# A change to a kernel

A Trainium2 kernel in raw Bass. Each change is traced through the code before it is run; then its result is given, and at the end why.

## The inputs

From the reference program:

~~~python
kernel_name = 'mk_cond_resid_d1_seqx_r4_3d6235'
_drawn_inputs = setup_inputs
def setup_inputs(seed: int=0):
    np.random.seed(seed)
    _w = jnp.asarray
    def _rec_inputs():
        import jax
        import jax.numpy as jnp
        _rk = jax.random.key(seed)
        x = -0.000125 + 0.9999 * jax.random.normal(jax.random.fold_in(_rk, 1), (64, 64, 1024), jnp.float32)
        _lenS = 64 - jax.random.randint(jax.random.fold_in(_rk, 7), (64,), 0, max(1, 64 // 4) + 1, jnp.int32)
        _lenS2 = 64 - jax.random.randint(jax.random.fold_in(_rk, 8), (64,), 0, max(1, 64 // 4) + 1, jnp.int32)
        itok_B_3_7 = jax.random.randint(jax.random.fold_in(_rk, 11), (64,), 3, 8, jnp.int32)
        return (x, itok_B_3_7)
    x, itok_B_3_7 = _rec_inputs()
    def _L0_cond_setup():
        import jax, jax.numpy as jnp
        import numpy as np
        RANK = 16
        ALPHA = 16.0
        SCALING = ALPHA / RANK
        N_ADAPTERS = 8
        IN_F = 1024
        OUT_F = 1024
        BATCH = 4
        SEQ = 512
        key = jax.random.key(seed)
        kx, ka, kb, ki = jax.random.split(key, 4)
        x = jax.random.normal(kx, (BATCH, SEQ, IN_F), dtype=jnp.float32)
        A = jax.random.normal(ka, (N_ADAPTERS, OUT_F, RANK), dtype=jnp.float32) * 0.02
        B = jax.random.normal(kb, (N_ADAPTERS, RANK, IN_F), dtype=jnp.float32) * 0.02
        adapter_ids = jax.random.randint(ki, (BATCH,), 0, N_ADAPTERS, dtype=jnp.int32)
        return {'x': x, 'A': A, 'B': B, 'adapter_ids': adapter_ids}
    _L0_cond_all = _L0_cond_setup()
    _L0_cond_in = {k: v for k, v in _L0_cond_all.items() if k in ('A', 'B')}
    del _L0_cond_all
    return {'x': x, 'itok_B_3_7': itok_B_3_7, 'L0_cond_A': _L0_cond_in['A'], 'L0_cond_B': _L0_cond_in['B']}
def setup_inputs(seed=0):
    import zlib
    import numpy as np
    out = dict(_drawn_inputs(seed))
    spreads = {}
    factors = {}
    for name, (base, spread) in spreads.items():
        noise = np.random.default_rng([zlib.crc32(name.encode()), seed]).standard_normal(out[name].shape)
        drawn = base * np.exp(spread * noise) if base else spread * noise
        out[name] = jnp.asarray(drawn.astype(out[name].dtype))
    for name, factor in factors.items():
        out[name] = (out[name] * factor).astype(out[name].dtype)
    return out
~~~

## The kernel

This version passes the check below.

~~~python
from contextlib import ExitStack
import numpy as np
import concourse.bass as bass
from concourse import mybir
def lora_kernel(nc: bass.Bass, x: bass.AP, ids: bass.AP, a_in: bass.AP, b_in: bass.AP, out: bass.AP):
    F32, F32R, I32 = mybir.dt.float32, mybir.dt.float32r, mybir.dt.int32
    ALU = mybir.AluOpType
    SEQS, SEQ, D = x.shape
    ADAPTERS, RANK, _ = b_in.shape
    P = 128
    CHUNKS = D // P
    PER_TILE = P // SEQ
    DUO_SEQS = 2 * PER_TILE
    DUOS = SEQS // DUO_SEQS
    TILES = 2 * DUOS
    BANK = 512
    HALF = CHUNKS // 2
    HALVES = D // BANK
    J = BANK // P
    QUAD = 2 * RANK
    K_UP = 4 * RANK
    UNITS = 4
    B_UNITS = 2
    A_BANKS = 5
    A_BANK_OF = (0, 1, 2, 3, 4, 0, 1, 2)
    A_BY_ACT = (1, 3)
    A_BY_DVE = (0, 2, 4, 5, 6, 7)
    B_HOME, A_HOME, PARTS_HOME, TURNED_HOME = TILES - 1, TILES - 2, TILES - 4, TILES - 6
    B_OWN = CHUNKS * RANK
    WARM_UPS = 21
    SQUARE = 2 * RANK
    PAIRS = ADAPTERS // 2
    PER_ROW = BANK // SQUARE
    SPLITS = 2
    PER_SPLIT = PAIRS // SPLITS
    rows = x.rearrange("s t d -> (s t) d").rearrange("(n p) d -> p n d", p=P)
    out_rows = out.rearrange("s t d -> (s t) d").rearrange("(n p) d -> p n d", p=P)
    LOADS = [(t, t + 1) for t in range(4)] + [(t, t + 2) for t in range(4, 10, 2)]
    LOADS += [(t, t + 4) for t in range(10, 30, 4)] + [(30, TILES)]
    STORES_BY_ACT = {4: (0, 4), 7: (4, 8), 10: (8, 12)}
    STORES = [(12, 18), (18, 22), (22, 24), (24, 26)] + [(t, t + 1) for t in range(26, TILES)]
    LOAD_OF = {tile: n for n, (first, end) in enumerate(LOADS) for tile in range(first, end)}
    ctx = ExitStack()
    with ctx:
        def sb(name, shape, dt=F32):
            return ctx.enter_context(nc.sbuf_tensor(name, shape, dt))
        def pb(name, shape):
            return ctx.enter_context(nc.psum_tensor(name, shape, F32))
        def sem(name):
            return ctx.enter_context(nc.semaphore(name))
        x_all = sb("x_all", [P, TILES, D])
        id_row = sb("id_row", [1, SEQS], I32)
        b_table = sb("b_table", [P, ADAPTERS * B_OWN])
        a_table = sb("a_table", [P, ADAPTERS * BANK], F32R)
        ident = sb("ident", [P, P])
        twice = sb("twice", [P, P], F32R)
        x_t = [sb(f"x_t{i}", [P, CHUNKS, 2, P]) for i in range(2)]
        b_duo = [sb(f"b_duo{i}", [P, DUO_SEQS, CHUNKS, QUAD]) for i in range(2)]
        bx_parts = [sb(f"bx_parts{i}", [P, DUO_SEQS, P], F32R) for i in range(2)]
        a_duo = [sb(f"a_duo{i}", [P, DUO_SEQS, BANK], F32R) for i in range(2)]
        b_nat = x_all[:, B_HOME, :]
        a_nat = x_all[:, A_HOME, :]
        a_parts = x_all[:, PARTS_HOME:A_HOME, :].rearrange("p n d -> p (n d)")
        a_turned = x_all[:, TURNED_HOME:PARTS_HOME, :].rearrange("p n d -> p (n d)")
        a_rounded = a_duo[1]
        t_bank = [pb(f"t_bank{i}", [P, BANK]) for i in range(2)]
        bx_bank = [pb(f"bx_bank{i}", [P, BANK]) for i in range(2)]
        y_banks = [pb(f"y_banks{i}", [P, D]) for i in range(2)]
        ids_loaded = sem("ids_loaded")
        a_loaded = sem("a_loaded")
        b_loaded = sem("b_loaded")
        x_loaded = [sem(f"x_loaded{n}") for n in range(len(LOADS))]
        stored = sem("stored")
        ident_steps = sem("ident_steps")
        parts_zeroed = sem("parts_zeroed")
        twice_zeroed = sem("twice_zeroed")
        twice_filled = sem("twice_filled")
        a_high_done = sem("a_high_done")
        a_rest_done = sem("a_rest_done")
        a_turned_done = sem("a_turned_done")
        a_rounded_done = sem("a_rounded_done")
        t_filled = sem("t_filled")
        t_copied = sem("t_copied")
        a_filled = sem("a_filled")
        a_copied_act = sem("a_copied_act")
        a_copied_dve = sem("a_copied_dve")
        a_gathered = sem("a_gathered")
        b_gathered = sem("b_gathered")
        bx_done = sem("bx_done")
        high_done = sem("high_done")
        rest_done = sem("rest_done")
        parts_done = sem("parts_done")
        y_filled = sem("y_filled")
        y_drained = sem("y_drained")
        sum_filled = sem("sum_filled")
        sum_copied = sem("sum_copied")
        block = ctx.enter_context(nc.Block())
        def a_bank(a):
            n = A_BANK_OF[a]
            if n == A_BANKS - 1:
                return bx_bank[1][:, :]
            return y_banks[n % 2][:, n // 2 * BANK:(n // 2 + 1) * BANK]
        def a_raw(split):
            size = PER_SPLIT * PER_ROW * RANK
            return a_nat[:, split * size:(split + 1) * size].rearrange("p (l r) -> p l r", r=RANK)
        def a_part(split, part):
            size = PER_SPLIT * BANK
            return (a_parts[:, split * size:(split + 1) * size]
                    .rearrange("p (l t r) -> p l t r", t=2, r=RANK)[:, :, part, :])
        def a_columns(a):
            return a_table[:, a * BANK:(a + 1) * BANK].rearrange("k (i m) -> k i m", i=SQUARE)
        def a_filled_columns(a):
            return a_bank(a).rearrange("k (m i) -> k i m", i=SQUARE)
        def own_tokens(duo, first_row, end_row):
            blocks = (bx_parts[duo % 2][first_row:end_row, :, :]
                      .rearrange("k (t s) (b n) -> k t (s b) n", t=2, b=PER_TILE))
            return blocks[:, :, 0::PER_TILE + 1, :]
        @block.sync
        def _(sp):
            sp.dma_start(a_nat.rearrange("p (j w) -> p j w", j=PAIRS),
                         a_in.rearrange("a (b m) r -> (a b) (m r)", m=PER_ROW).rearrange("(j p) w -> p j w", j=PAIRS)
                         ).then_inc(a_loaded, 16)
            for n, (first, end) in enumerate(LOADS):
                if end > TURNED_HOME:
                    sp.wait_ge(t_filled, B_UNITS)
                    sp.wait_ge(a_rounded_done, PAIRS)
                sp.dma_start(x_all[:, first:end, :], rows[:, first:end, :]).then_inc(x_loaded[n], 16)
            for first, end in STORES:
                if end <= TILES - 3:
                    sp.wait_ge(y_drained, end)
                elif end == TILES - 2:
                    sp.wait_ge(sum_copied, HALVES)
                else:
                    sp.wait_ge(y_drained, first)
                if end == TILES:
                    sp.wait_ge(sum_copied, HALVES + 1)
                sp.dma_start(out_rows[:, first:end, :], x_all[:, first:end, :]).then_inc(stored, 16)
            sp.wait_ge(stored, 16 * (len(STORES) + len(STORES_BY_ACT)))
        @block.gpsimd
        def _(pool):
            nc.gpsimd.memset(ident[:, :], 0.0).then_inc(ident_steps, 1)
            pool.wait_ge(ident_steps, 1)
            nc.gpsimd.affine_select(out=ident[:, :], in_=ident[:, :], compare_op=ALU.not_equal, fill=1.0,
                                    base=0, pattern=[[-1, P]], channel_multiplier=1).then_inc(ident_steps, 1)
            for i in range(2):
                nc.gpsimd.memset(bx_parts[i][:, :, :].bitcast(F32), 0.0).then_inc(parts_zeroed, 1)
            nc.gpsimd.memset(twice[:, :].bitcast(F32), 0.0).then_inc(twice_zeroed, 1)
            pool.wait_ge(ids_loaded, 16)
            def adapters_of(duo):
                return nc.values_load_multi_w_load_instructions(
                    id_row[0:1, duo * DUO_SEQS:(duo + 1) * DUO_SEQS], engines=[pool.engine],
                    min_val=0, max_val=ADAPTERS - 1,
                    skip_runtime_bounds_check_because="the ids are indices of the adapters")[1]
            def round_a(j):
                pool.wait_ge(a_turned_done, j + 1)
                nc.gpsimd.tensor_copy(a_rounded[:, j, :], a_turned[:, j * BANK:(j + 1) * BANK]
                                      ).then_inc(a_rounded_done, 1)
            def gather_b(duo, adapters):
                if duo >= 2:
                    pool.wait_ge(bx_done, duo - 1)
                for k in range(DUO_SEQS):
                    last = nc.gpsimd.tensor_copy(b_duo[duo % 2][:, k, :, :].rearrange("p c (e r) -> p c e r", e=2),
                                                 b_table[:, bass.ds(adapters[k] * B_OWN, B_OWN)]
                                                 .rearrange("p (c r) -> p c r", c=CHUNKS).unsqueeze(2)
                                                 .to_broadcast([P, CHUNKS, 2, RANK]))
                last.then_inc(b_gathered, 1)
            def gather_a(duo, adapters):
                if duo >= 2:
                    pool.wait_ge(y_filled, 2 * (duo - 1))
                for k in range(DUO_SEQS):
                    last = nc.gpsimd.tensor_copy(a_duo[duo % 2][:, k, :],
                                                 a_table[:, bass.ds(adapters[k] * BANK, BANK)])
                last.then_inc(a_gathered, 1)
            here = adapters_of(0)
            for j in range(PAIRS):
                round_a(j)
                if j == PAIRS // 2 - 1:
                    pool.wait_ge(t_copied, B_UNITS)
                    gather_b(0, here)
            for duo in range(DUOS):
                if duo + 1 < DUOS:
                    after = adapters_of(duo + 1)
                    gather_b(duo + 1, after)
                if duo == 0:
                    pool.wait_ge(a_copied_act, len(A_BY_ACT))
                    pool.wait_ge(a_copied_dve, len(A_BY_DVE))
                gather_a(duo, here)
                here = after
        @block.tensor
        def _(pe):
            pe.wait_ge(ident_steps, 2)
            for _ in range(WARM_UPS):
                nc.tensor.transpose(t_bank[0][:, 0:P], ident[:, :], ident[:, :])
            pe.wait_ge(b_loaded, 16)
            for unit in range(B_UNITS):
                for c in range(HALF):
                    last = nc.tensor.transpose(bx_bank[unit][:, c * P:(c + 1) * P],
                                               b_nat[:, (unit * HALF + c) * P:(unit * HALF + c + 1) * P], ident[:, :])
                last.then_inc(t_filled, 1)
            def a_pair(j):
                pe.wait_ge(a_rounded_done, j + 1)
                if j == 0:
                    pe.wait_ge(twice_filled, PAIRS)
                for e in range(2):
                    before = A_BANK_OF[2 * j + e] if 2 * j + e >= A_BANKS else None
                    if before in A_BY_ACT:
                        pe.wait_ge(a_copied_act, A_BY_ACT.index(before) + 1)
                    if before in A_BY_DVE:
                        pe.wait_ge(a_copied_dve, A_BY_DVE.index(before) + 1)
                    half = slice(e * K_UP, (e + 1) * K_UP)
                    last = nc.tensor.matmul(a_bank(2 * j + e), twice[half, :], a_rounded[half, j, :],
                                            start=True, stop=True)
                last.then_inc(a_filled, 1)
            def transpose_unit(duo, unit):
                tile, half = unit // 2, unit % 2
                load = LOAD_OF[2 * duo + tile]
                if unit == 0 or half == 0 and load > LOAD_OF[2 * duo]:
                    pe.wait_ge(x_loaded[load], 16)
                if duo or unit >= 2:
                    pe.wait_ge(t_copied, B_UNITS + UNITS * duo + unit - 1)
                for c in range(HALF):
                    at = (half * HALF + c) * P
                    last = nc.tensor.transpose(t_bank[unit % 2][:, c * P:(c + 1) * P],
                                               x_all[:, 2 * duo + tile, at:at + P], ident[:, :])
                last.then_inc(t_filled, 1)
            def down(duo, first, end):
                if first == 0:
                    pe.wait_ge(b_gathered, duo + 1)
                    if duo == 1:
                        pe.wait_ge(a_copied_dve, A_BY_DVE.index(A_BANKS - 1) + 1)
                pe.wait_ge(t_copied, B_UNITS + UNITS * duo + (3 if end <= HALF else 4))
                for c in range(first, end):
                    for k in range(DUO_SEQS):
                        tile, s = k // PER_TILE, k % PER_TILE
                        last = nc.tensor.matmul(bx_bank[duo % 2][k * QUAD:(k + 1) * QUAD, 0:SEQ],
                                                b_duo[duo % 2][:, k, c, :],
                                                x_t[duo % 2][:, c, tile, s * SEQ:(s + 1) * SEQ],
                                                start=(c == 0), stop=(c == CHUNKS - 1))
                if end == CHUNKS:
                    last.then_inc(bx_done, 1)
            def up(duo):
                pe.wait_ge(a_gathered, duo + 1)
                pe.wait_ge(parts_done, duo + 1)
                for tile in range(2):
                    if duo == 0:
                        pe.wait_ge(a_copied_act, len(A_BY_ACT))
                        pe.wait_ge(a_copied_dve, len(A_BY_DVE))
                    else:
                        pe.wait_ge(y_drained, 2 * (duo - 1) + tile + 1)
                    for s in range(PER_TILE):
                        for h in range(HALVES):
                            ranks = slice(h * K_UP, (h + 1) * K_UP)
                            k = tile * PER_TILE + s
                            last = nc.tensor.matmul(y_banks[tile][:, h * BANK:(h + 1) * BANK],
                                                    bx_parts[duo % 2][ranks, k, :], a_duo[duo % 2][ranks, k, :],
                                                    start=(s == 0), stop=(s == PER_TILE - 1))
                    last.then_inc(y_filled, 1)
            transpose_unit(0, 0)
            transpose_unit(0, 1)
            transpose_unit(0, 2)
            transpose_unit(0, 3)
            a_pair(0)
            a_pair(1)
            for duo in range(DUOS):
                if duo + 1 < DUOS:
                    transpose_unit(duo + 1, 0)
                    transpose_unit(duo + 1, 1)
                down(duo, 0, HALF)
                if duo == 0:
                    a_pair(2)
                    a_pair(3)
                if duo + 1 < DUOS:
                    transpose_unit(duo + 1, 2)
                    transpose_unit(duo + 1, 3)
                down(duo, HALF, CHUNKS)
                if 0 < duo < DUOS - 1:
                    up(duo - 1)
            def product(bank, duo, k, h, start, stop):
                ranks = slice(h * K_UP, (h + 1) * K_UP)
                return nc.tensor.matmul(bank, bx_parts[duo % 2][ranks, k, :], a_duo[duo % 2][ranks, k, :],
                                        start=start, stop=stop)
            def x_into(bank, tile, h):
                nc.tensor.matmul(bank, ident[:, :], x_all[:, tile, :][:, h * BANK:(h + 1) * BANK],
                                 start=True, stop=False)
            before, end = DUOS - 2, DUOS - 1
            for h in range(HALVES):
                x_into(t_bank[h][:, :], TILES - 3, h)
            pe.wait_ge(a_gathered, before + 1)
            pe.wait_ge(parts_done, before + 1)
            pe.wait_ge(y_drained, 2 * before - 1)
            for s in range(PER_TILE):
                for h in range(HALVES):
                    last = product(y_banks[0][:, h * BANK:(h + 1) * BANK], before, s, h, s == 0, s == PER_TILE - 1)
            last.then_inc(y_filled, 1)
            for s in range(PER_TILE):
                for h in range(HALVES):
                    last = product(t_bank[h][:, :], before, PER_TILE + s, h, False, s == PER_TILE - 1)
            last.then_inc(sum_filled, 1)
            pe.wait_ge(a_gathered, end + 1)
            pe.wait_ge(parts_done, end + 1)
            pe.wait_ge(y_drained, 2 * before)
            for s in range(PER_TILE):
                for h in range(HALVES):
                    last = product(y_banks[1][:, h * BANK:(h + 1) * BANK], end, s, h, s == 0, s == PER_TILE - 1)
            last.then_inc(y_filled, 1)
            pe.wait_ge(y_drained, 2 * before + 1)
            for s in range(PER_TILE):
                last = product(y_banks[0][:, 0:BANK], end, PER_TILE + s, 0, s == 0, s == PER_TILE - 1)
            last.then_inc(y_filled, 1)
            x_into(bx_bank[before % 2][:, :], TILES - 1, 1)
            for s in range(PER_TILE):
                last = product(bx_bank[before % 2][:, :], end, PER_TILE + s, 1, False, s == PER_TILE - 1)
            last.then_inc(sum_filled, 1)
        @block.scalar
        def _(act):
            act.dma_start(b_nat, b_in.rearrange("a r i -> (a r) i")).then_inc(b_loaded, 16)
            act.dma_start(id_row[:, :], ids.rearrange("(o s) -> o s", o=1)).then_inc(ids_loaded, 16)
            def double_parts(duo):
                act.wait_ge(rest_done, duo + 1)
                nc.scalar.copy(own_tokens(duo, K_UP, 2 * K_UP),
                               own_tokens(duo, 0, K_UP)).then_inc(parts_done, 1)
            act.wait_ge(a_loaded, 16)
            for split in range(SPLITS):
                nc.scalar.copy(a_part(split, 0).bitcast(F32R), a_raw(split)).then_inc(a_high_done, 1)
            for unit in range(B_UNITS):
                act.wait_ge(t_filled, unit + 1)
                nc.scalar.copy(
                    b_table[:, :].rearrange("p (a c r) -> p c a r", a=ADAPTERS, c=CHUNKS)
                    [:, unit * HALF:(unit + 1) * HALF],
                    bx_bank[unit][:, :].rearrange("p (c a r) -> p c a r", c=HALF, a=ADAPTERS)).then_inc(t_copied, 1)
            def copy_x(duo, unit):
                tile, half = unit // 2, unit % 2
                act.wait_ge(t_filled, B_UNITS + UNITS * duo + unit + 1)
                nc.scalar.copy(x_t[duo % 2][:, half * HALF:(half + 1) * HALF, tile, :],
                               t_bank[unit % 2][:, :].rearrange("p (c n) -> p c n", c=HALF)).then_inc(t_copied, 1)
            def copy_a(a):
                act.wait_ge(a_filled, a // 2 + 1)
                nc.scalar.copy(a_columns(a), a_filled_columns(a)).then_inc(a_copied_act, 1)
            def split_high(duo):
                act.wait_ge(bx_done, duo + 1)
                if duo < 2:
                    act.wait_ge(parts_zeroed, duo + 1)
                else:
                    act.wait_ge(y_filled, 2 * (duo - 1))
                for k in range(DUO_SEQS):
                    s = k % PER_TILE
                    last = nc.scalar.copy(bx_parts[duo % 2][0:QUAD, k, s * SEQ:(s + 1) * SEQ],
                                          bx_bank[duo % 2][k * QUAD:(k + 1) * QUAD, 0:SEQ])
                last.then_inc(high_done, 1)
            for unit in range(UNITS):
                copy_x(0, unit)
            copy_a(A_BY_ACT[0])
            for duo in range(DUOS):
                if duo in STORES_BY_ACT:
                    first, end = STORES_BY_ACT[duo]
                    act.wait_ge(y_drained, end)
                    act.dma_start(out_rows[:, first:end, :], x_all[:, first:end, :]).then_inc(stored, 16)
                if duo + 1 < DUOS:
                    copy_x(duo + 1, 0)
                    copy_x(duo + 1, 1)
                if duo == 0:
                    copy_a(A_BY_ACT[1])
                if duo == DUOS - 1:
                    split_high(duo)
                if duo:
                    double_parts(duo - 1)
                if duo + 1 < DUOS:
                    copy_x(duo + 1, 2)
                    copy_x(duo + 1, 3)
                if duo + 1 < DUOS:
                    split_high(duo)
            double_parts(DUOS - 1)
            act.wait_ge(sum_filled, 1)
            for h in range(HALVES):
                nc.scalar.copy(x_all[:, TILES - 3, :][:, h * BANK:(h + 1) * BANK],
                               t_bank[h][:, :]).then_inc(sum_copied, 1)
            act.wait_ge(sum_filled, 2)
            nc.scalar.copy(x_all[:, TILES - 1, :][:, BANK:D],
                           bx_bank[(DUOS - 2) % 2][:, :]).then_inc(sum_copied, 1)
        @block.vector
        def _(dve):
            for half in range(HALVES):
                dve.wait_ge(twice_zeroed, 1)
                dve.wait_ge(ident_steps, 2)
                for e in range(2):
                    quad = slice((2 * e + half) * SQUARE, (2 * e + half + 1) * SQUARE)
                    nc.vector.tensor_copy(twice[quad, half * K_UP:(half + 1) * K_UP].rearrange("p (e k) -> p e k", e=2),
                                          ident[quad, quad].unsqueeze(1).to_broadcast([SQUARE, 2, SQUARE])
                                          ).then_inc(twice_filled, 1)
            for split in range(SPLITS):
                dve.wait_ge(a_high_done, split + 1)
                nc.vector.tensor_tensor(a_part(split, 1).bitcast(F32R), a_raw(split), a_part(split, 0),
                                        ALU.subtract).then_inc(a_rest_done, 1)
                dve.wait_ge(a_rest_done, split + 1)
                for j in range(split * PER_SPLIT, (split + 1) * PER_SPLIT):
                    columns = slice(j * BANK, (j + 1) * BANK)
                    nc.vector.transpose(a_turned[:, columns], a_parts[:, columns]).then_inc(a_turned_done, 1)
            for a in A_BY_DVE:
                dve.wait_ge(a_filled, a // 2 + 1)
                nc.vector.tensor_copy(a_columns(a), a_filled_columns(a)).then_inc(a_copied_dve, 1)
            def split_rest(duo):
                dve.wait_ge(high_done, duo + 1)
                for k in range(DUO_SEQS):
                    s = k % PER_TILE
                    cols = slice(s * SEQ, (s + 1) * SEQ)
                    last = nc.vector.tensor_tensor(bx_parts[duo % 2][QUAD:K_UP, k, cols],
                                                   bx_bank[duo % 2][k * QUAD:(k + 1) * QUAD, 0:SEQ],
                                                   bx_parts[duo % 2][0:QUAD, k, cols], ALU.subtract)
                last.then_inc(rest_done, 1)
            def add_x(duo, tile):
                dve.wait_ge(y_filled, 2 * duo + tile + 1)
                here = x_all[:, 2 * duo + tile, :]
                product = y_banks[tile][:, :]
                nc.vector.tensor_tensor(here, product, here, ALU.add).then_inc(y_drained, 1)
            split_rest(0)
            for duo in range(1, DUOS - 1):
                add_x(duo - 1, 0)
                split_rest(duo)
                add_x(duo - 1, 1)
            split_rest(DUOS - 1)
            add_x(DUOS - 2, 0)
            dve.wait_ge(y_filled, TILES - 2)
            here = x_all[:, TILES - 2, :]
            product = y_banks[1][:, :]
            nc.vector.tensor_tensor(here, product, here, ALU.add).then_inc(y_drained, 1)
            dve.wait_ge(y_filled, TILES - 1)
            first_half = x_all[:, TILES - 1, :][:, 0:BANK]
            nc.vector.tensor_tensor(first_half, y_banks[0][:, 0:BANK], first_half, ALU.add).then_inc(y_drained, 1)
def kernel(x, itok_B_3_7, L0_cond_A, L0_cond_B):
    import concourse.bacc as bacc
    from concourse.bass_utils import run_bass_kernel_spmd
    nc = bacc.Bacc("TRN2", target_bir_lowering=False, num_devices=1)
    arrays, args = {}, []
    for name, a in (("x", x), ("ids", itok_B_3_7), ("A", L0_cond_A), ("B", L0_cond_B)):
        a = np.ascontiguousarray(a)
        arrays[f"in_{name}"] = a
        args.append(nc.dram_tensor(f"in_{name}", a.shape, mybir.dt.from_np(a.dtype), kind="ExternalInput").ap())
    out = nc.dram_tensor("out_y", x.shape, mybir.dt.float32, kind="ExternalOutput").ap()
    lora_kernel(nc, *args, out)
    return run_bass_kernel_spmd(nc, [arrays], core_ids=[0]).results[0]["out_y"]
~~~

## The check

Each version is built for the chip and then run in the instruction-level simulator with its race detector on. The run must end, and the outputs must be finite and agree with the reference within bounds. A version can fail by a data race, a semaphore race, a deadlock, NaN or inf, wrong values, a read of memory that it has not written, or a refusal by the build. The simulator fills memory that was never written with NaN and refuses most reads of bytes that still belong to an earlier tile.

## Change 1, to the kernel above

~~~diff
--- before.py
+++ after.py
@@ -28,6 +28,7 @@
     B_HOME, A_HOME, PARTS_HOME, TURNED_HOME = TILES - 1, TILES - 2, TILES - 4, TILES - 6
     B_OWN = CHUNKS * RANK
     WARM_UPS = 21
+    FLAT = (DUOS - 2, DUOS - 1)
     SQUARE = 2 * RANK
     PAIRS = ADAPTERS // 2
     PER_ROW = BANK // SQUARE
@@ -53,6 +54,8 @@
         b_table = sb("b_table", [P, ADAPTERS * B_OWN])
         a_table = sb("a_table", [P, ADAPTERS * BANK], F32R)
         ident = sb("ident", [P, P])
+        high_flat = sb("high_flat", [P, 2, SEQ], F32R)
+        rest_flat = sb("rest_flat", [P, 2, SEQ], F32R)
         twice = sb("twice", [P, P], F32R)
         x_t = [sb(f"x_t{i}", [P, CHUNKS, 2, P]) for i in range(2)]
         b_duo = [sb(f"b_duo{i}", [P, DUO_SEQS, CHUNKS, QUAD]) for i in range(2)]
@@ -89,6 +92,9 @@
         bx_done = sem("bx_done")
         high_done = sem("high_done")
         rest_done = sem("rest_done")
+        flat_high_done = sem("flat_high_done")
+        flat_rest_done = sem("flat_rest_done")
+        rest_copied = sem("rest_copied")
         parts_done = sem("parts_done")
         y_filled = sem("y_filled")
         y_drained = sem("y_drained")
@@ -126,14 +132,12 @@
                     sp.wait_ge(a_rounded_done, PAIRS)
                 sp.dma_start(x_all[:, first:end, :], rows[:, first:end, :]).then_inc(x_loaded[n], 16)
             for first, end in STORES:
-                if end <= TILES - 3:
+                if end <= TILES - 2:
                     sp.wait_ge(y_drained, end)
-                elif end == TILES - 2:
+                elif end == TILES - 1:
                     sp.wait_ge(sum_copied, HALVES)
                 else:
-                    sp.wait_ge(y_drained, first)
-                if end == TILES:
-                    sp.wait_ge(sum_copied, HALVES + 1)
+                    sp.wait_ge(y_drained, TILES - 1)
                 sp.dma_start(out_rows[:, first:end, :], x_all[:, first:end, :]).then_inc(stored, 16)
             sp.wait_ge(stored, 16 * (len(STORES) + len(STORES_BY_ACT)))
         @block.gpsimd
@@ -279,44 +283,48 @@
                 ranks = slice(h * K_UP, (h + 1) * K_UP)
                 return nc.tensor.matmul(bank, bx_parts[duo % 2][ranks, k, :], a_duo[duo % 2][ranks, k, :],
                                         start=start, stop=stop)
-            def x_into(bank, tile, h):
-                nc.tensor.matmul(bank, ident[:, :], x_all[:, tile, :][:, h * BANK:(h + 1) * BANK],
+            def x_into(h):
+                nc.tensor.matmul(t_bank[h][:, :], ident[:, :], x_all[:, TILES - 2, :][:, h * BANK:(h + 1) * BANK],
                                  start=True, stop=False)
+            def last_up(duo, tile, bank):
+                for s in range(PER_TILE):
+                    for h in range(HALVES):
+                        last = product(bank[:, h * BANK:(h + 1) * BANK], duo, tile * PER_TILE + s, h,
+                                       s == 0, s == PER_TILE - 1)
+                last.then_inc(y_filled, 1)
             before, end = DUOS - 2, DUOS - 1
-            for h in range(HALVES):
-                x_into(t_bank[h][:, :], TILES - 3, h)
             pe.wait_ge(a_gathered, before + 1)
             pe.wait_ge(parts_done, before + 1)
             pe.wait_ge(y_drained, 2 * before - 1)
+            last_up(before, 0, y_banks[0])
+            x_into(0)
+            pe.wait_ge(y_drained, 2 * before)
+            last_up(before, 1, y_banks[1])
+            x_into(1)
+            pe.wait_ge(a_gathered, end + 1)
+            pe.wait_ge(parts_done, end + 1)
             for s in range(PER_TILE):
                 for h in range(HALVES):
-                    last = product(y_banks[0][:, h * BANK:(h + 1) * BANK], before, s, h, s == 0, s == PER_TILE - 1)
-            last.then_inc(y_filled, 1)
-            for s in range(PER_TILE):
-                for h in range(HALVES):
-                    last = product(t_bank[h][:, :], before, PER_TILE + s, h, False, s == PER_TILE - 1)
+                    last = product(t_bank[h][:, :], end, s, h, False, s == PER_TILE - 1)
             last.then_inc(sum_filled, 1)
-            pe.wait_ge(a_gathered, end + 1)
-            pe.wait_ge(parts_done, end + 1)
-            pe.wait_ge(y_drained, 2 * before)
-            for s in range(PER_TILE):
-                for h in range(HALVES):
-                    last = product(y_banks[1][:, h * BANK:(h + 1) * BANK], end, s, h, s == 0, s == PER_TILE - 1)
-            last.then_inc(y_filled, 1)
             pe.wait_ge(y_drained, 2 * before + 1)
-            for s in range(PER_TILE):
-                last = product(y_banks[0][:, 0:BANK], end, PER_TILE + s, 0, s == 0, s == PER_TILE - 1)
-            last.then_inc(y_filled, 1)
-            x_into(bx_bank[before % 2][:, :], TILES - 1, 1)
-            for s in range(PER_TILE):
-                last = product(bx_bank[before % 2][:, :], end, PER_TILE + s, 1, False, s == PER_TILE - 1)
-            last.then_inc(sum_filled, 1)
+            last_up(end, 1, y_banks[0])
         @block.scalar
         def _(act):
             act.dma_start(b_nat, b_in.rearrange("a r i -> (a r) i")).then_inc(b_loaded, 16)
             act.dma_start(id_row[:, :], ids.rearrange("(o s) -> o s", o=1)).then_inc(ids_loaded, 16)
+            def copy_rest(duo):
+                act.wait_ge(flat_rest_done, FLAT.index(duo) + 1)
+                for k in range(DUO_SEQS):
+                    s = k % PER_TILE
+                    last = nc.scalar.copy(bx_parts[duo % 2][QUAD:K_UP, k, s * SEQ:(s + 1) * SEQ],
+                                          rest_flat[k * QUAD:(k + 1) * QUAD, duo % 2, :])
+                last.then_inc(rest_copied, 1)
             def double_parts(duo):
-                act.wait_ge(rest_done, duo + 1)
+                if duo in FLAT:
+                    act.wait_ge(rest_copied, FLAT.index(duo) + 1)
+                else:
+                    act.wait_ge(rest_done, duo + 1 - sum(d < duo for d in FLAT))
                 nc.scalar.copy(own_tokens(duo, K_UP, 2 * K_UP),
                                own_tokens(duo, 0, K_UP)).then_inc(parts_done, 1)
             act.wait_ge(a_loaded, 16)
@@ -338,6 +346,11 @@
                 nc.scalar.copy(a_columns(a), a_filled_columns(a)).then_inc(a_copied_act, 1)
             def split_high(duo):
                 act.wait_ge(bx_done, duo + 1)
+                if duo in FLAT:
+                    if duo - 2 in FLAT:
+                        act.wait_ge(flat_rest_done, FLAT.index(duo - 2) + 1)
+                    nc.scalar.copy(high_flat[:, duo % 2, :], bx_bank[duo % 2][:, 0:SEQ]).then_inc(flat_high_done, 1)
+                    act.wait_ge(flat_high_done, FLAT.index(duo) + 1)
                 if duo < 2:
                     act.wait_ge(parts_zeroed, duo + 1)
                 else:
@@ -345,7 +358,8 @@
                 for k in range(DUO_SEQS):
                     s = k % PER_TILE
                     last = nc.scalar.copy(bx_parts[duo % 2][0:QUAD, k, s * SEQ:(s + 1) * SEQ],
-                                          bx_bank[duo % 2][k * QUAD:(k + 1) * QUAD, 0:SEQ])
+                                          high_flat[k * QUAD:(k + 1) * QUAD, duo % 2, :] if duo in FLAT
+                                          else bx_bank[duo % 2][k * QUAD:(k + 1) * QUAD, 0:SEQ])
                 last.then_inc(high_done, 1)
             for unit in range(UNITS):
                 copy_x(0, unit)
@@ -360,23 +374,19 @@
                     copy_x(duo + 1, 1)
                 if duo == 0:
                     copy_a(A_BY_ACT[1])
-                if duo == DUOS - 1:
-                    split_high(duo)
-                if duo:
+                if duo and duo - 1 not in FLAT:
                     double_parts(duo - 1)
                 if duo + 1 < DUOS:
                     copy_x(duo + 1, 2)
                     copy_x(duo + 1, 3)
-                if duo + 1 < DUOS:
-                    split_high(duo)
-            double_parts(DUOS - 1)
+                split_high(duo)
+                if duo in FLAT:
+                    copy_rest(duo)
+                    double_parts(duo)
             act.wait_ge(sum_filled, 1)
             for h in range(HALVES):
-                nc.scalar.copy(x_all[:, TILES - 3, :][:, h * BANK:(h + 1) * BANK],
+                nc.scalar.copy(x_all[:, TILES - 2, :][:, h * BANK:(h + 1) * BANK],
                                t_bank[h][:, :]).then_inc(sum_copied, 1)
-            act.wait_ge(sum_filled, 2)
-            nc.scalar.copy(x_all[:, TILES - 1, :][:, BANK:D],
-                           bx_bank[(DUOS - 2) % 2][:, :]).then_inc(sum_copied, 1)
         @block.vector
         def _(dve):
             for half in range(HALVES):
@@ -399,6 +409,13 @@
                 dve.wait_ge(a_filled, a // 2 + 1)
                 nc.vector.tensor_copy(a_columns(a), a_filled_columns(a)).then_inc(a_copied_dve, 1)
             def split_rest(duo):
+                if duo in FLAT:
+                    dve.wait_ge(flat_high_done, FLAT.index(duo) + 1)
+                    if duo - 2 in FLAT:
+                        dve.wait_ge(rest_copied, FLAT.index(duo - 2) + 1)
+                    nc.vector.tensor_tensor(rest_flat[:, duo % 2, :], bx_bank[duo % 2][:, 0:SEQ],
+                                            high_flat[:, duo % 2, :], ALU.subtract).then_inc(flat_rest_done, 1)
+                    return
                 dve.wait_ge(high_done, duo + 1)
                 for k in range(DUO_SEQS):
                     s = k % PER_TILE
@@ -413,19 +430,20 @@
                 product = y_banks[tile][:, :]
                 nc.vector.tensor_tensor(here, product, here, ALU.add).then_inc(y_drained, 1)
             split_rest(0)
-            for duo in range(1, DUOS - 1):
+            for duo in range(1, DUOS - 2):
                 add_x(duo - 1, 0)
                 split_rest(duo)
                 add_x(duo - 1, 1)
+            split_rest(DUOS - 2)
+            add_x(DUOS - 3, 0)
+            add_x(DUOS - 3, 1)
             split_rest(DUOS - 1)
             add_x(DUOS - 2, 0)
-            dve.wait_ge(y_filled, TILES - 2)
-            here = x_all[:, TILES - 2, :]
-            product = y_banks[1][:, :]
+            add_x(DUOS - 2, 1)
+            dve.wait_ge(y_filled, TILES - 1)
+            here = x_all[:, TILES - 1, :]
+            product = y_banks[0][:, :]
             nc.vector.tensor_tensor(here, product, here, ALU.add).then_inc(y_drained, 1)
-            dve.wait_ge(y_filled, TILES - 1)
-            first_half = x_all[:, TILES - 1, :][:, 0:BANK]
-            nc.vector.tensor_tensor(first_half, y_banks[0][:, 0:BANK], first_half, ALU.add).then_inc(y_drained, 1)
 def kernel(x, itok_B_3_7, L0_cond_A, L0_cond_B):
     import concourse.bacc as bacc
     from concourse.bass_utils import run_bass_kernel_spmd
~~~

### Trace

1. Hunks in diff order.
   - `FLAT = (DUOS - 2, DUOS - 1)` is added.
   - SBUF tensors `high_flat` and `rest_flat`, each [128, 2, 64] F32R, are added.
   - Semaphores `flat_high_done`, `flat_rest_done` and `rest_copied` are added.
   - The store waits for the last tiles change.
   - The PE tail is rewritten: `x_into(h)` goes to `t_bank` for tile TILES-2, `last_up` is new, and the `bx_bank` sum is gone.
   - ACT gains `copy_rest`, and `double_parts`, `split_high`, the duo loop and the final sum copies change.
   - DVE `split_rest` gets a flat path, and its closing order changes.

2. Constants: SEQ=64, PER_TILE=2, DUO_SEQS=4, DUOS=16, TILES=32, QUAD=32, K_UP=64, UNITS=4, B_UNITS=2, so FLAT=(14, 15). `FLAT` follows the definition of `DUOS`. SBUF per partition: `x_all` 128 KiB, tables 20, `x_t` 16, `b_duo` 8, `bx_parts` 4, `a_duo` 16, plus about 1.25 for the small ones: 193.25 KiB. The new pair adds 1 KiB, well under the roughly 208 KiB that the Trainium skill's SBUF page gives. PSUM is unchanged at 8 banks.

3. Are the new operands legal? The flat copy takes `bx_bank[duo % 2][:, 0:SEQ]`, [128,64] in PSUM, into `high_flat[:, duo % 2, :]`, [128,64]. The four `down` matmuls write partitions 0-31 through 96-127, columns 0:64, so every byte read is written. The per-k copies go from partition 32k to 0 or 32, 32 partitions each, shape [32,64] on both sides. The DVE subtract has one PSUM and one SBUF input, hence no pair of SBUF inputs in different quadrants. All bytes that the new copies write into `bx_parts` for the matmuls are written as F32R.

4. ACT, iteration 13 (ordinary): copy_x(14,0), copy_x(14,1), double_parts(12) waiting `rest_done` 13, copy_x(14,2), copy_x(14,3), split_high(13). This matches the old order. Iteration 14: copy_x(15,0), copy_x(15,1), double_parts(13) with `rest_done` >= 14-0, copy_x(15,2), copy_x(15,3), split_high(14), copy_rest(14), double_parts(14). DVE raises `rest_done` in split_rest(0..13), 14 in all, so the wait can be met.

5. Can down(15) overwrite `bx_bank[1]` while split_rest(13) reads it? down(15,0,4) waits `t_copied` 2+60+3=65, raised by copy_x(15,2), which ACT issues after its wait `rest_done` 14. The chain holds. For down(14), copy_x(14,2) sits behind `rest_done` 13, which covers split_rest(12).

6. split_high(14): `bx_done` 15, flat copy, `flat_high_done` 1, then ACT's own wait on 1, so the read of `high_flat` after its write on the same engine is fenced. Next `y_filled` 26, which is up(12), the last reader of `bx_parts[0]`. DVE split_rest(14) waits `flat_high_done` 1 before it reads `bx_bank[0]`, and ACT reads only `high_flat` from then on. PE is meanwhile on `bx_bank[1]` or `y_banks`. No two engines share the bank.

7. Does double_parts(14) see both row groups? It reads rows 0:64: rows 0:32 come from split_high's four copies, rows 32:64 from copy_rest. Its wait is `rest_copied` 1, attached to the fourth rest copy. ACT is a strict FIFO according to the Trainium skill's PSUM page, and all eight writes are on ACT ahead of or at that increment, which fires on completion. The first three copies of each group were always published by the last one's increment, even across engines. No separate `high_done` wait is therefore needed. DVE's older writes to rows 32:64 of `bx_parts[0]`, from duo 12, ended before ACT passed `rest_done` 13. The zero columns of `bx_parts` stay untouched, since only columns s*64 to s*64+63 are written.

8. Iteration 15: `duo - 1 = 14` is in FLAT, so the earlier double_parts is skipped, and it was already done. split_high(15): `bx_done` 16, `high_flat[:,1,:]`, `flat_high_done` 2, then `y_filled` 28, i.e. up(13). Slot 1 of both flats is distinct from slot 0, and the `duo - 2 in FLAT` branches never run (12 and 13 are outside). copy_rest(15) waits `flat_rest_done` 2. double_parts(15) makes `parts_done` 16.

9. DVE order against PE. The loop over 1..13 drains through add_x(12,1), `y_drained` 26. Then split_rest(14), add_x(13,0) on `y_filled` 27, add_x(13,1) on 28, split_rest(15), add_x(14,0) on 29, add_x(14,1) on 30, final on 31. Could split_rest(14) stall DVE ahead of up(13)? It needs only `bx_done` 15, and PE runs down(14) before up(13). up(13) needs `y_drained` 25 and 26, already given. split_rest(15) needs `bx_done` 16 from PE's iteration 15, before any tail wait. ACT reaches split_high(15) once copy_rest(14) has `flat_rest_done` 1, which DVE gives before add_x(13,0). No cycle there.

10. PE tail, before=14. It waits `a_gathered` 15, `parts_done` 15 and `y_drained` 27 (tile 26 drained), then fills `y_banks[0]`, `y_filled` 29. Next `y_drained` 28, tile 27 drained, then `y_banks[1]`, 30. It then waits `a_gathered` 16: gather_a(15) needs `y_filled` 28, met. `parts_done` 16 depends on ACT and DVE, neither of which needs 29 or 30 before split_rest(15). The products for k=0,1 of duo 15 go to `t_bank`, `sum_filled` 1. `y_drained` 29 says that add_x(14,0) has emptied `y_banks[0]`, then `last_up(end, 1, y_banks[0])` with k=2,3 gives 31. The count is 28+3=31, as DVE expects.

11. `t_bank` reuse: down(15,4,8) waited `t_copied` 66, all of the copies, before `x_into`. Each `x_into` starts its own bank with start=True, and the products follow with start=False. The intervening last_up writes other banks, so no accumulate bits are cleared. `x_all[:, 30, :]` was loaded, since transpose_unit(15,0) waited on it.

12. Tile mapping and stores. k=0,1 of duo 15 are tile 30: `x_into` uses TILES-2=30, ACT copies into TILES-2, and store (30,31) waits `sum_copied` 2. Tiles 28 and 29 are drained by add_x(14,·), stores waiting 29 and 30. Tile 31 is drained whole from `y_banks[0]` and waits `y_drained` 31; the total is 30+1=31. The store count is unchanged. The removed second `sum_filled` and third `sum_copied` have no waiter left. ACT writes tile 30 only after `sum_filled`, which follows PE's reads of it.

13. Each new semaphore has one incrementing engine, and nothing clears it. Forecast: a pass. The riskiest new access is double_parts(14) reading `bx_parts` rows just written by ACT itself; `act.wait_ge(rest_copied, FLAT.index(duo) + 1)` closes it. The residual doubt lies with a builder check on the F32R copies between SBUF tensors, though the ordinary double_parts is of the same form.

Verdict before the run: it passes the check (chance of passing: 91 in 100).

### Result

The version passed the check. It also gave the right result on a Trainium2 chip.

## Why change 1 passed

A near version failed with a data race:

~~~text
PsumBankConflict: PSUM bank conflict (core 0): DVE READ(bx_bank0) and the earlier Activation READ(bx_bank0) both use PSUM bank 2, partitions 0-31, and nothing orders them: the earlier instruction is Activation instruction #147 and engine DVE is only synchronized with Activation instructions through #146.
Prior Instruction I-2586 : ACT TensorCopy wait:S[y_filled]>=26 out=[dt.float32r@bx_parts0_set:[[512, 32], [1, 64]]] in=[dt.float32@bx_bank0_set:[[512, 32], [1, 64]]] 
[cut]
~~~

From that version to this one:

~~~diff
--- before.py
+++ after.py
@@ -351,4 +351,5 @@
                         act.wait_ge(flat_rest_done, FLAT.index(duo - 2) + 1)
                     nc.scalar.copy(high_flat[:, duo % 2, :], bx_bank[duo % 2][:, 0:SEQ]).then_inc(flat_high_done, 1)
+                    act.wait_ge(flat_high_done, FLAT.index(duo) + 1)
                 if duo < 2:
                     act.wait_ge(parts_zeroed, duo + 1)
@@ -358,5 +359,6 @@
                     s = k % PER_TILE
                     last = nc.scalar.copy(bx_parts[duo % 2][0:QUAD, k, s * SEQ:(s + 1) * SEQ],
-                                          bx_bank[duo % 2][k * QUAD:(k + 1) * QUAD, 0:SEQ])
+                                          high_flat[k * QUAD:(k + 1) * QUAD, duo % 2, :] if duo in FLAT
+                                          else bx_bank[duo % 2][k * QUAD:(k + 1) * QUAD, 0:SEQ])
                 last.then_inc(high_done, 1)
             for unit in range(UNITS):
~~~

The place most open to breakage is the read of `bx_bank[duo % 2]` in duos 14 and 15. DVE now starts its subtract after `flat_high_done`, which ACT raises at the flat copy, before its four per-k copies.

The kernel holds because those copies take `high_flat[k * QUAD:(k + 1) * QUAD, duo % 2, :] if duo in FLAT`. After the increment ACT no longer touches the bank. The added `act.wait_ge(flat_high_done, FLAT.index(duo) + 1)` orders ACT's own write of `high_flat` before that read.

In the near version the per-k copies still read `bx_bank`. The message prints the one that waits for `y_filled` 26 and writes `bx_parts0`, so it belongs to duo 14. It is ACT #147, while DVE is synchronized only through #146, evidently the flat copy. Both engines read bank 2, partitions 0-31, unordered.

The deciding rule comes from the message and the Trainium skill's PSUM page: two engines may not use one bank and quadrant at once, two reads included. In the ordinary duos, and throughout the kernel before the change, `dve.wait_ge(high_done, duo + 1)` held DVE back until all four ACT copies had finished. This version's chip run was right; the near version on a chip is not run.

The trace in hindsight. The forecast was right. Step 6 decided it: DVE waits for `flat_high_done` before reading `bx_bank[0]`, and "ACT reads only `high_flat` from then on". It also named the self-wait that fences that read. Recounting agrees: 193.25 KiB before the change, `y_filled` 26 and 28 for the two flat duos, `t_copied` 65 and 66, `y_drained` 31 at the end. Step 13 ranked the `bx_parts` read in `double_parts(14)` as riskiest, whereas the near run failed at the bank read of step 6. The pass settles the doubt over a builder check on F32R copies between SBUF tensors. No step rested on left-out lines.

To carry over. When a reader on another engine is released by an earlier increment than before, list every later access the releasing engine still makes to that PSUM bank and quadrant, reads included. If those accesses are moved to a fresh SBUF copy, check that the copy's own completion is waited for.
